# Rescheduling of a hand-synchronised post-LN transformer layer: PE slot order, DVE/Pool split of early and last-batch work, and PE clock-keeping matmuls

A Trainium2 kernel in raw Bass, reviewed for correctness before it was run.

## The reference

~~~python
import numpy as np
import jax
import jax.numpy as jnp
def _softmax(x, axis=-1):
    return jax.nn.softmax(x, axis=axis)
def _gelu(x):
    return jax.nn.gelu(x, approximate=True)
def _silu(x):
    return jax.nn.silu(x)
def _sigmoid(x):
    return jax.nn.sigmoid(x)
def _layernorm(x, axis=-1, eps=1e-05):
    m = jnp.mean(x, axis=axis, keepdims=True)
    v = jnp.var(x, axis=axis, keepdims=True)
    return (x - m) / jnp.sqrt(v + eps)
def _scatter_add(tgt, idx, src, axis=0):
    return tgt.at[idx].add(src)
def _segment_sum(src, seg, n):
    return jax.ops.segment_sum(src, seg, n)
kernel_name = 'mk_seq_postln_d1_jaxref_r8_ff2d49'
def setup_inputs(seed: int=0):
    np.random.seed(seed)
    _w = jnp.asarray
    def _L0_attn_setup():
        import jax, jax.numpy as jnp
        import numpy as np
        B, S, D = (2, 256, 256)
        H, G = (16, 4)
        HD = D // H
        KV = HD * G
        key = jax.random.key(seed)
        ks = jax.random.split(key, 5)
        scale = 1.0 / np.sqrt(D)
        return {'x': jax.random.normal(ks[0], (B, S, D), dtype=jnp.float32), 'Wqkv': jax.random.normal(ks[1], (D, D + 2 * KV), dtype=jnp.float32) * scale, 'bqkv': jax.random.normal(ks[2], (D + 2 * KV,), dtype=jnp.float32) * 0.01, 'Wout': jax.random.normal(ks[3], (D, D), dtype=jnp.float32) * scale, 'bout': jax.random.normal(ks[4], (D,), dtype=jnp.float32) * 0.01}
    _L0_attn_in = _L0_attn_setup()
    def _L0_ffn_setup():
        import jax, jax.numpy as jnp
        import numpy as np
        GROUP_SIZE = 64
        def ternary_quant(w_fp32, g=GROUP_SIZE):
            w = w_fp32.astype(jnp.bfloat16)
            w_g = w.reshape(-1, g)
            scale = jnp.clip(jnp.mean(jnp.abs(w_g), axis=-1, keepdims=True), 1e-08, None)
            q = jnp.clip(jnp.round(w_g / scale), -1, 1)
            w_hat = (q * scale).reshape(w.shape)
            return w + jax.lax.stop_gradient(w_hat - w)
        def rms_norm(x):
            eps = jnp.finfo(x.dtype).eps.astype(jnp.float32)
            xf = x.astype(jnp.float32)
            inv = jax.lax.rsqrt(jnp.mean(xf * xf, axis=-1, keepdims=True) + eps)
            return (xf * inv).astype(x.dtype)
        key = jax.random.key(seed)
        k1, k2, k3 = jax.random.split(key, 3)
        B, S, D = (2, 256, 256)
        H = 4 * D
        x = jax.random.normal(k1, (B, S, D), dtype=jnp.float32).astype(jnp.bfloat16)
        w_gate_up = jax.random.normal(k2, (2 * H, D), dtype=jnp.float32) * 0.02
        w_proj = jax.random.normal(k3, (D, H), dtype=jnp.float32) * 0.02
        return {'x': x, 'w_gate_up': w_gate_up, 'w_proj': w_proj}
    _L0_ffn_in = _L0_ffn_setup()
    _d = {'L0_attn_x': _L0_attn_in['x'], 'L0_attn_Wqkv': _L0_attn_in['Wqkv'], 'L0_attn_bqkv': _L0_attn_in['bqkv'], 'L0_attn_Wout': _L0_attn_in['Wout'], 'L0_attn_bout': _L0_attn_in['bout'], 'L0_ffn_w_gate_up': _L0_ffn_in['w_gate_up'], 'L0_ffn_w_proj': _L0_ffn_in['w_proj']}
    _x0 = _d['L0_attn_x']
    _d['L0_attn_x'] = jax.random.normal(jax.random.fold_in(jax.random.key(seed), 1), (16, 256, 256), dtype=_x0.dtype)
    del _x0
    return _d
def reference(L0_attn_x, L0_attn_Wqkv, L0_attn_bqkv, L0_attn_Wout, L0_attn_bout, L0_ffn_w_gate_up, L0_ffn_w_proj):
    def _L0_attn_ref(x, Wqkv, bqkv, Wout, bout):
        import jax, jax.numpy as jnp
        import numpy as np
        B, S, D = (2, 256, 256)
        H, G = (16, 4)
        HD = D // H
        KV = HD * G
        b, s, _ = x.shape
        qkv = x @ Wqkv + bqkv
        q, k, v = jnp.split(qkv, [D, D + KV], axis=-1)
        q = q.reshape(b, s, H, HD)
        k = jnp.tile(k.reshape(b, s, G, HD), (1, 1, H // G, 1))
        v = jnp.tile(v.reshape(b, s, G, HD), (1, 1, H // G, 1))
        scores = jnp.einsum('bqhd,bkhd->bhqk', q, k) / HD
        prob = jax.nn.softmax(scores, axis=-1)
        out = jnp.einsum('bhqk,bkhd->bqhd', prob, v).reshape(b, s, D)
        return out @ Wout + bout
    def _L0_ffn_ref(x, w_gate_up, w_proj):
        import jax, jax.numpy as jnp
        import numpy as np
        GROUP_SIZE = 64
        def ternary_quant(w_fp32, g=GROUP_SIZE):
            w = w_fp32.astype(jnp.bfloat16)
            w_g = w.reshape(-1, g)
            scale = jnp.clip(jnp.mean(jnp.abs(w_g), axis=-1, keepdims=True), 1e-08, None)
            q = jnp.clip(jnp.round(w_g / scale), -1, 1)
            w_hat = (q * scale).reshape(w.shape)
            return w + jax.lax.stop_gradient(w_hat - w)
        def rms_norm(x):
            eps = jnp.finfo(x.dtype).eps.astype(jnp.float32)
            xf = x.astype(jnp.float32)
            inv = jax.lax.rsqrt(jnp.mean(xf * xf, axis=-1, keepdims=True) + eps)
            return (xf * inv).astype(x.dtype)
        wq_gu = ternary_quant(w_gate_up)
        gu = jnp.einsum('bsd,hd->bsh', x, wq_gu)
        gate, up = jnp.split(gu, 2, axis=-1)
        h = jax.nn.silu(gate) * up
        hn = rms_norm(h)
        wq_p = ternary_quant(w_proj)
        return jnp.einsum('bsh,dh->bsd', hn, wq_p)
    x = L0_attn_x
    x = _layernorm(x + _L0_attn_ref(x, L0_attn_Wqkv, L0_attn_bqkv, L0_attn_Wout, L0_attn_bout), axis=-1)
    x = _layernorm(x + _L0_ffn_ref(x, L0_ffn_w_gate_up, L0_ffn_w_proj), axis=-1)
    return x
_drawn_inputs = setup_inputs
def setup_inputs(seed=0):
    import zlib
    import numpy as np
    out = dict(_drawn_inputs(seed))
    spreads = {}
    factors = {'L0_attn_bqkv': 5.485, 'L0_attn_bout': 5.462}
    for name, (base, spread) in spreads.items():
        noise = np.random.default_rng([zlib.crc32(name.encode()), seed]).standard_normal(out[name].shape)
        drawn = base * np.exp(spread * noise) if base else spread * noise
        out[name] = jnp.asarray(drawn.astype(out[name].dtype))
    for name, factor in factors.items():
        out[name] = (out[name] * factor).astype(out[name].dtype)
    return out
~~~

## The kernel before

This version passed the check below.

Parts that the change does not touch are left out, as marked.

~~~python
from contextlib import ExitStack
import concourse.bass as bass
from concourse import mybir
ALU = mybir.AluOpType
ACT = mybir.ActivationFunctionType
AX = mybir.AxisListType
F32 = mybir.dt.float32
F32R = mybir.dt.float32r
BF16 = mybir.dt.bfloat16
P = 128
B, S, D = 16, 256, 256
H, G, HD = 16, 4, 16
KV = G * HD
F = 4 * D
TT = S // P
DT = D // P
FT = F // P
Q_GROUP = 64
BLOCK = 32
LN_EPS = 1e-5
RMS_EPS = 2.0 ** -23
SLOTS = 8
LOAD_X = 0
X_T = 1
PROJ_Q = 2
PROJ_K = 4
SAVE_Q = 2
STACK_QK = 3
STACK_REST = 8
MAX0 = 9
PROJ_V = 7
SHIFT_T = (13, 17)
EXP0 = 15
PV0 = 16
PV_NORM = (20, 24)
PV_BACK = (21, 25)
LOAD_RES = 22
ADD_BOUT = 24
PROJ_O = 26
# ... lines 40 to 43 left out
Y_COPY = 40
TWO_BANKS = SLOTS * (B - 1) + EXP0 + SLOTS
SUM_SQ = 40
LN2_STATS = 42
LN2_APPLY = 48
STORE = 50
X_HIGH = 1
Q_COPY = 2
Q_LOW = 2
V_COPY = 7
SHIFT_SPLIT = (13, 17)
O_ADD = 26
RSTD1 = 27
X1_HIGH = 29
X1_LOW = 30
GATE0 = 31
H0 = 31
H_HIGH0 = 32
H_LOW0 = 32
MEAN_SQ = 40
INV = 40
RSTD2 = 44
SHORT_ORDER = ("max0", "q", "max1", "sq", "k", "shift0", "o", "shift1", "v", "x", "x1")
SHORT_OFFSET = {"v": PROJ_V, "x": X_T, "q": PROJ_Q, "shift0": SHIFT_T[0], "shift1": SHIFT_T[1],
                "o": PROJ_O, "k": PROJ_K, "x1": X1_T, "sq": SUM_SQ}
SHORT_USES = [(m, name) for m in range(SLOTS) for name in SHORT_ORDER
              if name not in SHORT_OFFSET or SHORT_OFFSET[name] % SLOTS == m]
BANK_TABLE = {0: {"max0": 2, "max1": 1, "sq": 0},
              1: {"max0": 0, "max1": 2, "x": 0, "shift1": 1},
              2: {"max0": 2, "max1": 0, "q": 1, "o": 2},
              3: {"max0": 2, "max1": 1},
              4: {"max0": 0, "max1": 2, "k": 1},
              5: {"max0": 2, "max1": 1, "shift0": 0, "x1": 2},
              6: {"max0": 0, "max1": 1},
              7: {"max0": 0, "max1": 1, "v": 0}}
BANK = {(m, name): BANK_TABLE[m][name] for m, name in SHORT_USES}
W_READ = (1, 2, 3, 5, 8, 10, 12, 14, 16, 18, 20, 22)
W_MAKE = 1
W_TURN = (5, 8, 9, 10, 12, 14, 16, 18, 20, 22, 24, 26)
W_LATER = 9
CLOCK_FROM, CLOCK_TO = 2, 30
W_POOL_FROM = 4
LAST = SLOTS * B + STORE
LATE = SLOTS * (B + 1)
LOOP_FROM, BODY = 64, 2 * SLOTS
LOOPS = (SLOTS * B - LOOP_FROM) // BODY
def first_head(c):
    return 8 * (c // 4) + c % 4
def quadrant(g, i):
    return 2 * (g % 2) + i
class Step:
    def __init__(self, b, s, it):
        self.b, self.s, self.it = b, s, it
        self.par = b % 2
    def count(self, per, extra):
        v = per * self.b + extra
        assert self.it is None or v > 0
        return v if self.it is None else self.it * (2 * per) + v
    def count2(self, per, extra):
        v = per * (self.b // 2) + extra
        assert self.it is None or v > 0
        return v if self.it is None else self.it * per + v
    def seq(self):
        return self.b if self.it is None else self.it * 2 + self.b
class Slot:
    def __init__(self, t, it=None):
        self.t, self.it = t, it
    def once(self, offset):
        if (self.t - offset) % SLOTS:
            return None
        return self.chunk(offset)
    def chunk(self, offset):
        b, s = divmod(self.t - offset, SLOTS)
        if self.it is None and not 0 <= b < B:
            return None
        return Step(b, s, self.it)
def wait(eng, sem, value):
    if isinstance(value, int):
        if value > 0:
            eng.wait_ge(sem, value)
    else:
        eng.wait_ge(sem, value)
def run_slots(eng, slot):
    for t in range(LOOP_FROM):
        slot(Slot(t))
    with eng.Fori(0, LOOPS) as it:
        for t in range(BODY):
            slot(Slot(LOOP_FROM + t, it))
    for t in range(LOOP_FROM + BODY * LOOPS, LAST):
        slot(Slot(t))
def keys(n):
    if n.it is None and n.t == PROJ_Q:
        return Step(0, 0, None)
    st = n.once(PROJ_K)
    return st if st and (st.it is not None or st.b) else None
def late(n):
    return n.it is None and n.t >= LATE
def sums_on_dve(st):
    return st.it is None and st.b == B - 1
def previous_use(slot, position, uses):
    for back in range(slot.t + 1):
        earlier = Slot(slot.t - back, slot.it)
        for use in sorted(uses, key=lambda u: -u[1]):
            st = earlier.once(use[0])
            if st and (back or use[1] < position):
                return st, use
    return None
def postln_layer(nc, x, Wqkv, bqkv, Wout, bout, w_gate_up, w_proj, out):
    ctx = ExitStack()
    with ctx:
        def sb(name, shape, dt=F32):
            return ctx.enter_context(nc.sbuf_tensor(name, shape, dt))
        def ps(name, shape, dt=F32):
            return ctx.enter_context(nc.psum_tensor(name, shape, dt))
        def sem(name):
            return ctx.enter_context(nc.semaphore(name))
        NGU = 2 * F // P
        wgu_raw = sb("wgu_raw", [P, NGU, D])
        wp_raw = sb("wp_raw", [P, DT, F])
        PW = 2 * D
        PG = PW // Q_GROUP
# ... lines 165 to 191 left out
        q_dram = nc.dram_tensor("q_dram", [2, 2, D, S], F32)
        k_dram = nc.dram_tensor("k_dram", [2, 2, KV, S], F32)
        SROWS = 4 * HD
        PAD = SROWS + 1
        XROWS = PAD + 2
# ... lines 197 to 202 left out
        NB = S // BLOCK
# ... lines 204 to 283 left out
        for r in range(0, NGU, 2):
            pieces.append((wgu_raw[:, r:r + 2, :],
                           w_gate_up.rearrange("(t p) d -> p t d", p=P)[:, r:r + 2, :], [a * D + k * P for k in range(DT) for a in range(2)],
                           wguT[:, :, r * P:(r + 2) * P]))
        for k in range(0, FT, 2):
            pieces.append((wp_raw[:, :, k * P:(k + 2) * P],
                           w_proj.rearrange("(t p) d -> p t d", p=P)[:, :, k * P:(k + 2) * P], [r * 2 * P + a * P for a in range(2) for r in range(DT)],
                           wpT[:, k:k + 2, :]))
        turn_banks = (ffn_ps, down_ps)
        def alternate(n, st):
            return n.it is None and n.t >= TWO_BANKS and st.s % 2 == 1
        def gate_up_bank(n, st, half):
            return exp_ps[:, half, 0:S] if alternate(n, st) else ffn_ps[:, half, :]
        def piece(n, later):
            return W_READ.index(n.t - later) if n.it is None and n.t - later in W_READ else None
        def turned_piece(n, later):
            return W_TURN.index(n.t - later) if n.it is None and n.t - later in W_TURN else None
        def w_dve_count(c):
            return 3 * min(c, W_POOL_FROM) + max(c - W_POOL_FROM, 0)
        def w_pool_count(c):
            return 2 * min(c, W_POOL_FROM) + 4 * max(c - W_POOL_FROM, 0)
        block = ctx.enter_context(nc.Block())
        @block.sync
        def _(sp):
            sp.dma_start(xn[:, 0], x[0].rearrange("(t p) d -> p t d", p=P)).then_inc(x_loaded[0], 16)
            sp.dma_start(xn[:, 1], x[1].rearrange("(t p) d -> p t d", p=P)).then_inc(x_loaded[1], 16)
            for c in range(W_LATER):
                sp.dma_start(pieces[c][0], pieces[c][1]).then_inc(w_loaded[c], 16)
            def sp_wait(semaphore, value):
                wait(sp, semaphore, value)
                if not isinstance(value, int):
                    sp.sem_inc(sp_waited, 1)
            def stack_queries(st, half):
                for c in range(4):
                    sp.dma_start(
                        q_st[c * HD:(c + 1) * HD, st.par, half * H // 2:(half + 1) * H // 2].bitcast(F32),
                        q_dram[st.par, c // 2, half * D // 2:(half + 1) * D // 2].rearrange("(h d) t -> d h t", d=HD)
                    ).then_inc(q_stacked[half][st.par], 16)
            def stack_keys(st):
                sp_wait(k_saved[st.par], st.count2(16, 16))
                for c in range(4):
                    sp.dma_start(
                        k_st[c * HD:(c + 1) * HD, st.par].bitcast(F32),
                        k_dram[st.par, c % 2].rearrange("(g d) t -> d g t", d=HD)).then_inc(k_stacked[st.par], 16)
            def slot(n):
                if st := keys(n):
                    sp_wait(k_lo, st.count(1, 1))
                    sp_wait(k_stacked[st.par], st.count2(64, 0))
                    sp.dma_start(k_dram[st.par].rearrange("a p t -> p a t"), k_p[:].bitcast(F32)
# ... lines 333 to 345 left out
                if n.it is None and n.t == STACK_QK + 1:
                    for g in range(G):
                        for i in range(2):
                            at, row = BLOCK * quadrant(g, i) + HD * (g // 2), HD * (g + 4 * i)
                            sp.dma_start(wo[at:at + HD], Wout.rearrange("(h r) n -> r h n", h=2)[row:row + HD]
                                         ).then_inc(wo_loaded, 16)
                    sp.dma_start(bo[:], bout.partition_broadcast(P)).then_inc(wo_loaded, 16)
                    for c in range(W_LATER, len(pieces)):
                        sp.dma_start(pieces[c][0], pieces[c][1]).then_inc(w_loaded[c], 16)
# ... lines 355 to 383 left out
        def _(pe):
            def products(dst, lhs, rhs, start=True, stop=True):
                pairs = list(zip(lhs, rhs))
                for i, (a, b) in enumerate(pairs):
# ... lines 388 to 390 left out
            def turn_weights(c):
                pe.wait_ge(w_pool, w_pool_count(c + 1))
                if c >= 2:
                    pe.wait_ge(w_ev, c - 1)
                flat = w_hat[:, c % 4].rearrange("p g e -> p (g e)")
                for i, at in enumerate(pieces[c][2]):
                    last = pe.transpose(turn_banks[c % 2][:].rearrange("p a b -> p (a b)").bitcast(BF16)[:, i * P:(i + 1) * P],
                                        flat[:, at:at + P], ident_bf[:])
                last.then_inc(w_tr, 1)
            released_by = {"v": (v_copied, 1, 1), "x": (xT_copied, 1, 1), "q": (q_read, 1, 1), "shift0": (shift_split, 2, 1),
                           "shift1": (shift_split, 2, 2),
# ... lines 402 to 404 left out
            for (m, name), bank in BANK.items():
# ... lines 406 to 410 left out
                short_users[bank].append(use)
            def use_short(n, name):
                if found := previous_use(n, SHORT_ORDER.index(name), short_users[BANK[n.t % SLOTS, name]]):
                    st, (_, _, released, per, extra) = found
                    wait(pe, released, st.count(per, extra))
                return short(n, name)
            def max_scores(n, st, i):
                if i == 0 and st.s == 0:
                    wait(pe, k_stacked[st.par], st.count2(64, 64))
# ... lines 420 to 423 left out
                for t in range(TT):
                    last = pe.matmul(bank[:, t * S:(t + 1) * S], q_st[0:PAD, st.par, head, t * P:(t + 1) * P],
                                     k_st[0:PAD, st.par, st.s % 4, :], start=True, stop=True)
                last.then_inc(max_scored, 1)
            def exp_scores(st):
                wait(pe, shift_loaded[st.s // 4], st.count(32, 32))
                wait(pe, exp_done, st.count(8, st.s))
                for t in range(TT):
                    last = pe.matmul(exp_ps[:, t, :], k_st[:, st.par, st.s % 4, t * P:(t + 1) * P],
                                     q_st[:, st.par, first_head(st.s):first_head(st.s) + 5:4, :], start=True, stop=True)
                last.then_inc(exp_scored, 1)
            def gate_up(n, st):
                wait(pe, x1T_hi, st.count(1, 1))
                if st.it is None and st.b == 0 and st.s == 0:
                    pe.wait_ge(w_ev, len(pieces))
                if alternate(n, st) and n.t - SLOTS < TWO_BANKS and st.s == 1:
                    wait(pe, exp_done, SLOTS * B)
                wait(pe, h_done, st.count(8, st.s - 1 if n.it is None and n.t > TWO_BANKS else st.s))
                for a in range(2):
                    if a:
                        wait(pe, x1T_lo, st.count(1, 1))
                    for half in range(2):
                        c = half * F + st.s * P
                        first = a == 0 and (half == 0 or alternate(n, st))
                        for k in range(DT):
                            last = pe.matmul(gate_up_bank(n, st, half), wguT[:, k, c:c + P], x1T[a][:, st.par, k, :],
                                             start=first and k == 0, stop=a == 1 and k == DT - 1,
                                             skip_group_check=True)
                last.then_inc(ffn_made, 1)
            def down(st):
                wait(pe, h_lo, st.count(8, st.s + 1))
# ... lines 455 to 457 left out
                for t in range(TT):
                    for a in range(2):
                        last = pe.matmul(down_ps[:, t, :], h_p[a][:, st.s % 4, t * P:(t + 1) * P], wpT[:, st.s, :],
                                         start=(st.s == 0 and t == 0 and a == 0), stop=(st.s == FT - 1 and a == 1),
                                         skip_group_check=True)
                last.then_inc(down_done, 1)
            def times_v(st):
                wait(pe, exp_done, st.count(8, st.s + 1))
# ... lines 466 to 468 left out
                for t in range(TT):
                    for s in (st.s - 1, st.s):
                        for i in range(2):
                            r = 32 * quadrant(s % 4, i)
                            last = pe.matmul(pv_ps[r:r + 32, s % 4 // 2, :], v_ones[:, st.par, t, s % 4, :],
                                             probs[:, s % 4, t, i, :], start=(t == 0), stop=(t == TT - 1),
                                             tile_position=(0, r))
                last.then_inc(pv_done, 1)
            def turn(bank, src, done):
                for i, blk in enumerate(src):
                    last = pe.transpose(bank[:, i * P:(i + 1) * P], blk, ident[:])
                last.then_inc(done, 1)
            def turn_maxima(bank, st, half):
                wait(pe, max_taken, st.count(16, 8 * half + 8))
                pe.transpose(bank[0:H * TT // 2, 0:P], row_max[:, st.par, half * H:(half + 1) * H], ident[:]
                             ).then_inc(shift_turned, 1)
            def keep_clock(n, count):
                if n.it is not None or not CLOCK_FROM <= n.t < CLOCK_TO:
                    return
                turned = sum(at < n.t for at in W_TURN)
                if turned:
                    pe.wait_ge(w_ev, turned - 1)
                for _ in range(count):
                    pe.matmul(turn_banks[turned % 2][:, 0, 0:P], ident[:], ident[:], start=True, stop=True)
            def slot(n):
                if st := n.chunk(FFN0):
                    gate_up(n, st)
                if st := n.chunk(MAX0):
                    if st.it is None and st.b == 0 and st.s == 0:
                        pe.wait_ge(k_ones, 1)
                        pe.wait_ge(q_zeros[0], 1)
                        pe.wait_ge(q_zeros[1], 1)
                    max_scores(n, st, 0)
                if st := n.chunk(EXP0):
                    exp_scores(st)
                if st := n.once(PROJ_Q):
                    bank = use_short(n, "q")
                    wait(pe, xT_copied, st.count(1, 1))
                    if st.it is None and st.b == 0:
                        pe.wait_ge(wqkv_loaded, 16)
                    for m in range(DT):
                        last = products(bank[:, m * S:(m + 1) * S], [wqkv[:, k, m * P:(m + 1) * P] for k in range(DT)],
                                        [xT[:, k, :] for k in range(DT)])
                    last.then_inc(q_made, 1)
                if st := n.chunk(MAX0):
                    max_scores(n, st, 1)
                if (st := n.chunk(PV0)) and st.s % 2:
                    times_v(st)
                if st := n.once(SUM_SQ):
                    bank = use_short(n, "sq")
                    wait(pe, h_summed, st.count(FT - 1, FT - 1))
                    for t in range(TT):
                        last = pe.matmul(bank[:, t:t + 1], sq_sum[:, st.par, t * P:(t + 1) * P], ones[:],
                                         start=True, stop=True)
                    last.then_inc(sq_summed, 1)
                if st := keys(n):
                    bank = use_short(n, "k") if n.t > PROJ_Q else short(n, "k")
                    last = products(bank[:, 0:S], [wqkv[:, k, D:] for k in range(DT)],
                                    [xT[:, k, :] for k in range(DT)])
                    last.then_inc(k_made, 1)
                if st := n.once(SHIFT_T[0]):
                    bank = use_short(n, "shift0")
                    turn_maxima(bank, st, 0)
                if st := n.once(PROJ_O):
                    bank = use_short(n, "o")
                    wait(pe, att_turned, st.count(2, 2))
                    if st.it is None and st.b == 0:
                        pe.wait_ge(wo_loaded, 16 * (2 * G + 1))
                    for t in range(TT):
                        last = products(bank[:, t * D:(t + 1) * D], [attT[:, m, t * P:(t + 1) * P] for m in range(DT)],
                                        [wo[:, m, :] for m in range(DT)])
                    last.then_inc(o_made, 1)
                if st := n.once(SHIFT_T[1]):
                    bank = use_short(n, "shift1")
                    turn_maxima(bank, st, 1)
                keep_clock(n, 2)
                if st := n.once(PROJ_V):
                    bank = use_short(n, "v")
                    wait(pe, k_copied, st.count(1, 1))
                    turn(bank, [kv_f[:, t * P:(t + 1) * P] for t in range(TT)], v_made)
                keep_clock(n, 2)
                if st := n.chunk(DOWN0):
                    down(st)
                if st := n.once(X_T):
                    bank = use_short(n, "x")
                    wait(pe, x_loaded[st.par], st.count2(16, 16))
                    turn(bank, [xn[:, st.par, t, k * P:(k + 1) * P] for k in range(DT) for t in range(TT)], xT_made)
                if (c := turned_piece(n, 0)) is not None:
                    turn_weights(c)
                if st := n.once(X1_T):
                    bank = use_short(n, "x1")
                    wait(pe, x1_done, st.count(TT, TT))
                    turn(bank, [x1[:, st.par, t, k * P:(k + 1) * P] for k in range(DT) for t in range(TT)], x1_turned)
            run_slots(pe, slot)
        @block.scalar
        def _(act):
            act.dma_start(wqkv[:], Wqkv.rearrange("(t p) n -> p t n", p=P)).then_inc(wqkv_loaded, 16)
            with nc.allow_non_contiguous_dma("bias columns"):
                act.dma_start(bq[:], bqkv[0:D].rearrange("(t p) -> p t", p=P)).then_inc(bias_loaded, 16)
                act.dma_start(bkv[:], bqkv[D:].rearrange("(p o) -> p o", o=1)).then_inc(bias_loaded, 16)
            def read_weights(c):
                raw = pieces[c][0]
# ... lines 571 to 582 left out
            def slot(n):
# ... lines 584 to 594 left out
                if (c := turned_piece(n, 1)) is not None:
                    act.wait_ge(w_tr, c + 1)
                    high(pieces[c][3], turn_banks[c % 2][:].rearrange("p a b -> p (a b)").bitcast(BF16)[:, 0:4 * P]
                         .rearrange("p (k t) -> p k t", k=2)).then_inc(w_ev, 1)
                if st := n.chunk(EXP0):
                    wait(act, exp_scored, st.count(8, st.s + 1))
# ... lines 601 to 606 left out
                if st := n.once(Q_COPY):
                    if st.it is None and st.b == 0:
                        act.wait_ge(bias_loaded, 16 * 2)
                        act.activation(bq_s[:], bq[:], ACT.Identity, scale=1.0 / HD).then_inc(bq_scaled, 1)
                        act.wait_ge(bq_scaled, 1)
                    wait(act, q_made, st.count(1, 1))
                    wait(act, q_lo, st.count(1, 0))
                    for m in range(DT):
                        last = act.activation(q_f[:, m, :], short(n, "q")[:, m * S:(m + 1) * S], ACT.Identity,
                                              bias=bq_s[:, m:m + 1], scale=1.0 / HD)
                    last.then_inc(q_read, 1)
                    if st.it is not None or st.b > 0:
                        wait(act, q_saved[1 - st.par], Step(st.b - 1, 0, st.it).count2(16, 16))
                    wait(act, q_read, st.count(1, 1))
                    high(q_p[:, 0], q_f[:]).then_inc(q_copied, 1)
                if st := keys(n):
                    wait(act, k_made, st.count(1, 1))
                    wait(act, k_lo, st.count(1, 0))
                    wait(act, v_made, st.count(1, 0))
                    if st.it is not None or st.b > 0:
                        wait(act, k_saved[1 - st.par], Step(st.b - 1, 0, st.it).count2(16, 16))
                    act.activation(kv_f[:], short(n, "k")[:, 0:S], ACT.Identity, bias=bkv[:, 0:1])
                    act.activation(k_p[:, 0, :], short(n, "k")[0:KV, 0:S], ACT.Identity, bias=bkv[0:KV, 0:1]
                                   ).then_inc(k_copied, 1)
                if st := n.chunk(H_HIGH0):
                    wait(act, h_done, st.count(8, st.s + 1))
# ... lines 633 to 643 left out
                if st := n.once(X1_HIGH):
                    wait(act, x1_turned, st.count(1, 1))
                    wait(act, ffn_made, st.count(8, -8))
                    high(x1T[0][:, st.par], both(n, "x1")).then_inc(x1T_hi, 1)
                if st := n.once(Y_COPY):
                    wait(act, down_done, st.count(8, 8))
# ... lines 650 to 659 left out
        def _(dve):
            dve.memset(k_st[SROWS:XROWS].bitcast(F32), 1.0).then_inc(k_ones, 1)
            dve.memset(q_st[SROWS:PAD, 0].bitcast(F32), 0.0).then_inc(q_zeros[0], 1)
            def low(dst, src, hi):
                return dve.tensor_tensor(dst, src, hi.bitcast(F32), ALU.subtract)
            def both(n, name):
# ... lines 666 to 673 left out
            def shift_rows(n, st, half):
                src = short(n, f"shift{half}")[0:H * TT // 2, 0:P]
                hi, lo = shift_p[half]
                wait(dve, shift_turned, st.count(2, half + 1))
                wait(dve, shift_loaded[half], st.count(32, 0))
                dve.tensor_scalar(hi[:], src, -1.0, None, ALU.mult).then_inc(shift_hi, 1)
                wait(dve, shift_hi, st.count(2, half + 1))
                dve.scalar_tensor_tensor(lo[:], src, -1.0, hi[:].bitcast(F32), ALU.mult, ALU.subtract
                                         ).then_inc(shift_split, 1)
            def x1_low(n, st):
                wait(dve, x1T_hi, st.count(1, 1))
                low(x1T[1][:, st.par], both(n, "x1"), x1T[0][:, st.par]).then_inc(x1T_lo, 1)
            def tern_weights(c):
                dve.wait_ge(w_act, 3 * c + 3)
                dve.tensor_reduce(w_sum[:], w_abs[:, c % 2], AX.X, ALU.add).then_inc(w_red, 1)
                dve.wait_ge(w_red, 3 * c + 1)
                dve.tensor_scalar(w_scale[:, c % 2], w_sum[:], 1.0 / Q_GROUP, 1e-8, ALU.mult, ALU.max).then_inc(w_red, 1)
                dve.wait_ge(w_red, 3 * c + 2)
                dve.tensor_scalar(w_half[:], w_scale[:, c % 2], 0.5, None, ALU.mult).then_inc(w_red, 1)
                dve.wait_ge(w_red, 3 * c + 3)
                if c >= 4:
                    dve.wait_ge(w_tr, c - 3)
                half = w_half[:].unsqueeze(2).broadcast_to([P, PG, Q_GROUP])
                scale = w_scale[:, c % 2].unsqueeze(2).broadcast_to([P, PG, Q_GROUP])
                hat = w_hat[:, c % 4]
                dve.tensor_tensor(hat, w_abs[:, c % 2], half, ALU.is_gt).then_inc(w_dve, 1)
                if c < W_POOL_FROM:
                    dve.wait_ge(w_dve, 3 * c + 1)
                    dve.tensor_tensor(hat, hat, scale, ALU.mult).then_inc(w_dve, 1)
                    dve.wait_ge(w_dve, 3 * c + 2)
                    dve.tensor_tensor(hat, hat, w_sign[:, c % 2], ALU.mult).then_inc(w_dve, 1)
            def slot(n):
                if st := n.chunk(MAX0):
                    take_maximum(n, st, 0)
                if st := n.once(LN2_STATS):
# ... lines 709 to 711 left out
                    for t in range(TT):
                        dve.scalar_tensor_tensor(r2[:, t, :], y_sb[:, t, :], inv[:, t:t + 1], x1[:, st.par, t, :],
                                                 ALU.mult, ALU.add).then_inc(r2_done, 1)
                    for t in range(TT):
                        wait(dve, r2_done, st.count(TT, t + 1))
# ... lines 717 to 723 left out
                if st := n.chunk(GATE0):
                    wait(dve, tanh_done, st.count(8, st.s + 1))
                    dve.scalar_tensor_tensor(gated[:, st.s % 2, :], tanh[:, st.s % 2, :], 1.0, gate_up_bank(n, st, 1),
                                             ALU.add, ALU.mult).then_inc(gated_done, 1)
                if st := n.chunk(H0):
                    wait(dve, gated_done, st.count(8, st.s + 1))
# ... lines 730 to 740 left out
                if (st := n.once(X1_LOW)) and not late(n):
                    x1_low(n, st)
                if st := n.chunk(MAX0):
                    take_maximum(n, st, 1)
                if (c := piece(n, W_MAKE)) is not None:
                    tern_weights(c)
                if st := n.once(SHIFT_SPLIT[1]):
                    shift_rows(n, st, 1)
                if st := n.once(MEAN_SQ):
                    wait(dve, sq_summed, st.count(1, 1))
                    dve.tensor_scalar(ms[:], short(n, "sq")[:, 0:TT], 1.0 / F, 4.0 * RMS_EPS, ALU.mult, ALU.add
                                      ).then_inc(ms_done, 1)
                for half in range(2):
                    if st := n.once(PV_NORM[half]):
                        wait(dve, pv_done, st.count(4, 2 * half + 2))
                        wait(dve, att_done, st.count(2, half))
                        dve.transpose(pvT[:], pv_ps[:].rearrange("p g t -> p (g t)")).then_inc(pv_turned, 1)
                        wait(dve, pv_turned, st.count(2, half + 1))
                        dve.reciprocal(den_r[:], pvT[:].rearrange("p (n e) -> p n e", e=BLOCK)[:, :, HD]
                                       ).then_inc(den_done, 1)
                    if st := n.once(PV_BACK[half]):
                        wait(dve, att_done, st.count(2, half + 1))
                        wait(dve, o_made, st.count(1, 0))
                        dve.transpose(attT[:, half, :], attB[:]).then_inc(att_turned, 1)
                if st := n.once(V_COPY):
                    wait(dve, v_made, st.count(1, 1))
                    wait(dve, pv_done, st.count(4, -4))
                    v = short(n, "v")[:, 0:TT * P].rearrange("p (t r g d) -> p t r g d", t=TT, r=2, g=G)
                    for t in range(TT):
                        last = dve.tensor_copy(v_ones[:, st.par, t, :, 0:HD], v[:, t, 1])
                    last.then_inc(v_copied, 1)
                if st := n.once(O_ADD):
                    wait(dve, o_made, st.count(1, 1))
                    wait(dve, bout_added, st.count(1, 1))
                    wait(dve, x1_done, st.count(TT, 0))
                    dve.tensor_tensor(r1[:], both(n, "o"), res[:, st.par], ALU.add).then_inc(r1_done, 1)
# ... lines 777 to 785 left out
        def _(pool):
            pool.memset(ident[:], 0.0).then_inc(consts_made, 1)
            pool.memset(ones[:], 1.0)
            pool.memset(minus_half[:], -0.5)
# ... lines 790 to 792 left out
            pool.wait_ge(consts_made, 1)
            pool.affine_select(out=ident[:], in_=ident[:], compare_op=ALU.not_equal, fill=1.0, base=0,
                               pattern=[[-1, P]], channel_multiplier=1).then_inc(consts_made, 1)
            pool.wait_ge(consts_made, 2)
            pool.tensor_copy(ident_bf[:], ident[:]).then_inc(consts_made, 1)
            pool.wait_ge(consts_made, 3)
            pool.memset(q_st[SROWS:PAD, 1].bitcast(F32), 0.0).then_inc(q_zeros[1], 1)
            pool.wait_ge(q_zeros[1], 1)
            def rsqrt(dst, src, done):
                pool.tensor_tensor(dst, src, minus_half[:], ALU.pow).then_inc(done, 1)
            def slot(n):
                for half in range(2):
                    if st := n.once(PV_BACK[half]):
                        wait(pool, den_done, st.count(2, half + 1))
                        wait(pool, att_turned, st.count(2, half))
                        pool.tensor_tensor(
                            attB[:].rearrange("p (b g d) -> p g b d", b=NB, g=2),
                            pvT[:].rearrange("p (g b e) -> p g b e", g=2, b=NB)[:, :, :, 0:HD],
                            den_r[:].rearrange("p (g b) -> p g b", g=2).unsqueeze(3).broadcast_to([P, 2, NB, HD]),
                            ALU.mult).then_inc(att_done, 1)
                if st := n.chunk(H_LOW0):
                    wait(pool, h_hi, st.count(8, st.s + 1))
                    wait(pool, down_done, st.count(8, st.s - 3))
                    pool.tensor_tensor(h_p[1][:, st.s % 4, :], h_f[:, st.s % 2, :],
                                       h_p[0][:, st.s % 4, :].bitcast(F32), ALU.subtract).then_inc(h_lo, 1)
                    if st.s and not sums_on_dve(st):
                        wait(pool, h_squared, st.count(8, st.s + 1))
                        wait(pool, h_summed, st.count(FT - 1, st.s - 1))
                        pool.tensor_tensor(sq_sum[:, st.par, :], sq_sum[:, st.par, :], h_sq[:, st.s % 2, :], ALU.add
                                           ).then_inc(h_summed, 1)
                if st := n.once(RSTD1):
                    wait(pool, var1_done, st.count(TT, TT))
                    pool.tensor_tensor(ve1[:], mv1[:, :, 1], ln_eps[:], ALU.add).then_inc(ve1_done, 1)
                    wait(pool, ve1_done, st.count(1, 1))
                    rsqrt(rstd1[:], ve1[:], rstd1_done)
                    wait(pool, rstd1_done, st.count(1, 1))
                    pool.tensor_tensor(mean1[:], mv1[:, :, 0], minus_one[:], ALU.mult).then_inc(mean1_done, 1)
                    wait(pool, mean1_done, st.count(1, 1))
                    pool.tensor_tensor(shift1[:], mean1[:], rstd1[:], ALU.mult).then_inc(shift1_done, 1)
                if st := n.once(INV):
                    wait(pool, ms_done, st.count(1, 1))
                    rsqrt(inv[:], ms[:], inv_done)
                if st := n.once(Q_LOW):
                    wait(pool, q_copied, st.count(1, 1))
                    pool.tensor_tensor(q_p[:, 1], q_f[:], q_p[:, 0].bitcast(F32), ALU.subtract).then_inc(q_lo, 1)
                if st := keys(n):
                    wait(pool, k_copied, st.count(1, 1))
                    pool.tensor_tensor(k_p[:, 1, :], kv_f[0:KV, :], k_p[:, 0, :].bitcast(F32), ALU.subtract
                                       ).then_inc(k_lo, 1)
                if (c := piece(n, W_MAKE)) is not None:
                    pool.wait_ge(w_dve, w_dve_count(c + 1))
                    hat = w_hat[:, c % 4]
                    if c >= W_POOL_FROM:
                        scale = w_scale[:, c % 2].unsqueeze(2).broadcast_to([P, PG, Q_GROUP])
                        pool.tensor_tensor(hat, hat, scale, ALU.mult).then_inc(w_pool, 1)
                        pool.wait_ge(w_pool, w_pool_count(c) + 1)
                        pool.tensor_tensor(hat, hat, w_sign[:, c % 2], ALU.mult).then_inc(w_pool, 1)
                        pool.wait_ge(w_pool, w_pool_count(c) + 2)
                    pool.tensor_tensor(hat, hat, w_bf[:, c % 2], ALU.subtract).then_inc(w_pool, 1)
                    pool.wait_ge(w_pool, w_pool_count(c + 1) - 1)
                    pool.tensor_tensor(hat, hat, w_bf[:, c % 2], ALU.add).then_inc(w_pool, 1)
                if st := n.once(RSTD2):
# ... lines 855 to 858 left out
                    wait(pool, rstd2_done, st.count(1, 1))
                    pool.tensor_tensor(mean2[:], mv2[:, :, 0], minus_one[:], ALU.mult).then_inc(mean2_done, 1)
                    wait(pool, mean2_done, st.count(1, 1))
                    pool.tensor_tensor(shift2[:], mean2[:], rstd2[:], ALU.mult).then_inc(shift2_done, 1)
                if st := n.once(ADD_BOUT):
                    if st.it is None and st.b == 0:
                        pool.wait_ge(wo_loaded, 16 * (2 * G + 1))
                    wait(pool, res_loaded[st.par], st.count2(16, 16))
                    for t in range(TT):
                        last = pool.tensor_tensor(res[:, st.par, t, :], res[:, st.par, t, :], bo[:], ALU.add)
                    last.then_inc(bout_added, 1)
            run_slots(pool, slot)
_INS = ["L0_attn_x", "L0_attn_Wqkv", "L0_attn_bqkv", "L0_attn_Wout", "L0_attn_bout", "L0_ffn_w_gate_up",
        "L0_ffn_w_proj"]
def kernel(**inputs):
# ... lines 874 to 879 left out
    for name in _INS:
        a = _np.ascontiguousarray(inputs[name])
        arrays[f"in_{name}_dram"] = a
        args.append(nc.dram_tensor(f"in_{name}_dram", a.shape, _mybir.dt.from_np(a.dtype), kind="ExternalInput").ap())
    out = nc.dram_tensor("out_0_dram", (B, S, D), _mybir.dt.float32, kind="ExternalOutput").ap()
# ... lines 885 to 888 left out
~~~

## The change

The change shortens the pipeline's fill and tail. For the first two batches and the last one, the attention normalisation multiply moves from Pool to DVE. The low half of the keys moves to DVE for the first three batches. On PE, both score maxima now come ahead of the Q and output projections, and a longer run of dummy matmuls at slot 8 keeps the array clock warm.

~~~diff
--- before.py
+++ after.py
@@ -62,9 +62,9 @@
 H_LOW0 = 32
 MEAN_SQ = 40
 INV = 40
 RSTD2 = 44
-SHORT_ORDER = ("max0", "q", "max1", "sq", "k", "shift0", "o", "shift1", "v", "x", "x1")
+SHORT_ORDER = ("max0", "max1", "q", "o", "sq", "k", "shift0", "shift1", "v", "x", "x1")
 SHORT_OFFSET = {"v": PROJ_V, "x": X_T, "q": PROJ_Q, "shift0": SHIFT_T[0], "shift1": SHIFT_T[1],
                 "o": PROJ_O, "k": PROJ_K, "x1": X1_T, "sq": SUM_SQ}
 SHORT_USES = [(m, name) for m in range(SLOTS) for name in SHORT_ORDER
               if name not in SHORT_OFFSET or SHORT_OFFSET[name] % SLOTS == m]
@@ -81,8 +81,9 @@
 W_MAKE = 1
 W_TURN = (5, 8, 9, 10, 12, 14, 16, 18, 20, 22, 24, 26)
 W_LATER = 9
 CLOCK_FROM, CLOCK_TO = 2, 30
+CLOCK_WAIT, CLOCK_LONG = 8, 18
 W_POOL_FROM = 4
 LAST = SLOTS * B + STORE
 LATE = SLOTS * (B + 1)
 LOOP_FROM, BODY = 64, 2 * SLOTS
@@ -139,8 +140,12 @@
 def late(n):
     return n.it is None and n.t >= LATE
 def sums_on_dve(st):
     return st.it is None and st.b == B - 1
+def product_on_pool(st):
+    return st.it is not None or 2 <= st.b < B - 1
+def low_keys_on_pool(st):
+    return st.it is not None or st.b >= 3
 def previous_use(slot, position, uses):
     for back in range(slot.t + 1):
         earlier = Slot(slot.t - back, slot.it)
         for use in sorted(uses, key=lambda u: -u[1]):
@@ -301,8 +306,14 @@
         def w_dve_count(c):
             return 3 * min(c, W_POOL_FROM) + max(c - W_POOL_FROM, 0)
         def w_pool_count(c):
             return 2 * min(c, W_POOL_FROM) + 4 * max(c - W_POOL_FROM, 0)
+        def normalised(eng):
+            return eng.tensor_tensor(
+                attB[:].rearrange("p (b g d) -> p g b d", b=NB, g=2),
+                pvT[:].rearrange("p (g b e) -> p g b e", g=2, b=NB)[:, :, :, 0:HD],
+                den_r[:].rearrange("p (g b) -> p g b", g=2).unsqueeze(3).broadcast_to([P, 2, NB, HD]),
+                ALU.mult).then_inc(att_done, 1)
         block = ctx.enter_context(nc.Block())
         @block.sync
         def _(sp):
             sp.dma_start(xn[:, 0], x[0].rearrange("(t p) d -> p t d", p=P)).then_inc(x_loaded[0], 16)
@@ -500,8 +511,10 @@
                         pe.wait_ge(q_zeros[1], 1)
                     max_scores(n, st, 0)
                 if st := n.chunk(EXP0):
                     exp_scores(st)
+                if st := n.chunk(MAX0):
+                    max_scores(n, st, 1)
                 if st := n.once(PROJ_Q):
                     bank = use_short(n, "q")
                     wait(pe, xT_copied, st.count(1, 1))
                     if st.it is None and st.b == 0:
@@ -509,10 +522,17 @@
                     for m in range(DT):
                         last = products(bank[:, m * S:(m + 1) * S], [wqkv[:, k, m * P:(m + 1) * P] for k in range(DT)],
                                         [xT[:, k, :] for k in range(DT)])
                     last.then_inc(q_made, 1)
-                if st := n.chunk(MAX0):
-                    max_scores(n, st, 1)
+                if st := n.once(PROJ_O):
+                    bank = use_short(n, "o")
+                    wait(pe, att_turned, st.count(2, 2))
+                    if st.it is None and st.b == 0:
+                        pe.wait_ge(wo_loaded, 16 * (2 * G + 1))
+                    for t in range(TT):
+                        last = products(bank[:, t * D:(t + 1) * D], [attT[:, m, t * P:(t + 1) * P] for m in range(DT)],
+                                        [wo[:, m, :] for m in range(DT)])
+                    last.then_inc(o_made, 1)
                 if (st := n.chunk(PV0)) and st.s % 2:
                     times_v(st)
                 if st := n.once(SUM_SQ):
                     bank = use_short(n, "sq")
@@ -528,17 +548,8 @@
                     last.then_inc(k_made, 1)
                 if st := n.once(SHIFT_T[0]):
                     bank = use_short(n, "shift0")
                     turn_maxima(bank, st, 0)
-                if st := n.once(PROJ_O):
-                    bank = use_short(n, "o")
-                    wait(pe, att_turned, st.count(2, 2))
-                    if st.it is None and st.b == 0:
-                        pe.wait_ge(wo_loaded, 16 * (2 * G + 1))
-                    for t in range(TT):
-                        last = products(bank[:, t * D:(t + 1) * D], [attT[:, m, t * P:(t + 1) * P] for m in range(DT)],
-                                        [wo[:, m, :] for m in range(DT)])
-                    last.then_inc(o_made, 1)
                 if st := n.once(SHIFT_T[1]):
                     bank = use_short(n, "shift1")
                     turn_maxima(bank, st, 1)
                 keep_clock(n, 2)
@@ -554,8 +565,12 @@
                     wait(pe, x_loaded[st.par], st.count2(16, 16))
                     turn(bank, [xn[:, st.par, t, k * P:(k + 1) * P] for k in range(DT) for t in range(TT)], xT_made)
                 if (c := turned_piece(n, 0)) is not None:
                     turn_weights(c)
+                if n.it is None and n.t == CLOCK_WAIT:
+                    pe.wait_ge(w_ev, 1)
+                    for _ in range(CLOCK_LONG):
+                        pe.matmul(turn_banks[0][:, 0, 0:P], ident[:], ident[:], start=True, stop=True)
                 if st := n.once(X1_T):
                     bank = use_short(n, "x1")
                     wait(pe, x1_done, st.count(TT, TT))
                     turn(bank, [x1[:, st.par, t, k * P:(k + 1) * P] for k in range(DT) for t in range(TT)], x1_turned)
@@ -682,8 +697,12 @@
                                          ).then_inc(shift_split, 1)
             def x1_low(n, st):
                 wait(dve, x1T_hi, st.count(1, 1))
                 low(x1T[1][:, st.par], both(n, "x1"), x1T[0][:, st.par]).then_inc(x1T_lo, 1)
+            def turn_attention(st, half):
+                wait(dve, att_done, st.count(2, half + 1))
+                wait(dve, o_made, st.count(1, 0))
+                dve.transpose(attT[:, half, :], attB[:]).then_inc(att_turned, 1)
             def tern_weights(c):
                 dve.wait_ge(w_act, 3 * c + 3)
                 dve.tensor_reduce(w_sum[:], w_abs[:, c % 2], AX.X, ALU.add).then_inc(w_red, 1)
                 dve.wait_ge(w_red, 3 * c + 1)
@@ -757,12 +776,18 @@
                         dve.transpose(pvT[:], pv_ps[:].rearrange("p g t -> p (g t)")).then_inc(pv_turned, 1)
                         wait(dve, pv_turned, st.count(2, half + 1))
                         dve.reciprocal(den_r[:], pvT[:].rearrange("p (n e) -> p n e", e=BLOCK)[:, :, HD]
                                        ).then_inc(den_done, 1)
-                    if st := n.once(PV_BACK[half]):
-                        wait(dve, att_done, st.count(2, half + 1))
-                        wait(dve, o_made, st.count(1, 0))
-                        dve.transpose(attT[:, half, :], attB[:]).then_inc(att_turned, 1)
+                        if not product_on_pool(st):
+                            wait(dve, den_done, st.count(2, half + 1))
+                            wait(dve, att_turned, st.count(2, half))
+                            normalised(dve)
+                            turn_attention(st, half)
+                    if (st := n.once(PV_BACK[half])) and product_on_pool(st):
+                        turn_attention(st, half)
+                if (st := keys(n)) and not low_keys_on_pool(st):
+                    wait(dve, k_copied, st.count(1, 1))
+                    low(k_p[:, 1, :], kv_f[0:KV, :], k_p[:, 0, :]).then_inc(k_lo, 1)
                 if st := n.once(V_COPY):
                     wait(dve, v_made, st.count(1, 1))
                     wait(dve, pv_done, st.count(4, -4))
                     v = short(n, "v")[:, 0:TT * P].rearrange("p (t r g d) -> p t r g d", t=TT, r=2, g=G)
@@ -801,16 +826,12 @@
             def rsqrt(dst, src, done):
                 pool.tensor_tensor(dst, src, minus_half[:], ALU.pow).then_inc(done, 1)
             def slot(n):
                 for half in range(2):
-                    if st := n.once(PV_BACK[half]):
+                    if (st := n.once(PV_BACK[half])) and product_on_pool(st):
                         wait(pool, den_done, st.count(2, half + 1))
                         wait(pool, att_turned, st.count(2, half))
-                        pool.tensor_tensor(
-                            attB[:].rearrange("p (b g d) -> p g b d", b=NB, g=2),
-                            pvT[:].rearrange("p (g b e) -> p g b e", g=2, b=NB)[:, :, :, 0:HD],
-                            den_r[:].rearrange("p (g b) -> p g b", g=2).unsqueeze(3).broadcast_to([P, 2, NB, HD]),
-                            ALU.mult).then_inc(att_done, 1)
+                        normalised(pool)
                 if st := n.chunk(H_LOW0):
                     wait(pool, h_hi, st.count(8, st.s + 1))
                     wait(pool, down_done, st.count(8, st.s - 3))
                     pool.tensor_tensor(h_p[1][:, st.s % 4, :], h_f[:, st.s % 2, :],
@@ -834,9 +855,9 @@
                     rsqrt(inv[:], ms[:], inv_done)
                 if st := n.once(Q_LOW):
                     wait(pool, q_copied, st.count(1, 1))
                     pool.tensor_tensor(q_p[:, 1], q_f[:], q_p[:, 0].bitcast(F32), ALU.subtract).then_inc(q_lo, 1)
-                if st := keys(n):
+                if (st := keys(n)) and low_keys_on_pool(st):
                     wait(pool, k_copied, st.count(1, 1))
                     pool.tensor_tensor(k_p[:, 1, :], kv_f[0:KV, :], k_p[:, 0, :].bitcast(F32), ALU.subtract
                                        ).then_inc(k_lo, 1)
                 if (c := piece(n, W_MAKE)) is not None:
~~~

## The check

The check is the build for the chip, then a run in the instruction-level simulator with its race detector on. The run must end, and the outputs must be finite and agree with the reference within bounds. The ways it can end:

A. it passes
B. a data race: two accesses to the same memory (SBUF, PSUM or DRAM) that nothing orders, a PSUM bank conflict among them
C. a semaphore race: a wait that different increments can meet, or an increment or clear that is not ordered with a wait and can change what the wait sees
D. deadlock or hang: instructions wait on each other for ever, whether the build finds the cycle, the simulator stops, or the run times out
E. NaN or inf turns up in an output or on the way
F. wrong values: finite, but they differ from the reference by more than the check allows
G. a read of memory that was never written or still holds another tile's data, or an access out of bounds
H. the build refuses the kernel: no space, an operand or instruction that the hardware rules do not allow, or a check of the builder such as low-precision accumulation
I. the chip stops the program with an error

## The review, before the run

**PSUM short banks.** `SHORT_ORDER` must match PE's issue order, because `previous_use` derives each bank wait from it. PE now issues max0, exp, max1, q, o, PV, sq, k, shift0, shift1, v, down, x, x1, which matches the tuple.
- `q` and `o` occur only at slot residue 2, and `sq` only at residue 0. The only real swap is therefore max1 with q at residue 2.
- The banks there are max0:2, max1:0, q:1, o:2.
- max1 finds `x` of the slot before in bank 0 and waits on `xT_copied`. q finds shift1 in bank 1. o finds max0 of its own slot and waits for that maximum to be taken.
- max0 at residue 3 finds o as the latest user of bank 2. When o is out of range it falls back to max0. Safe.

**attB, pvT, den_r, attT.** `product_on_pool` is false for b = 0, 1 and 15, and true in the loop. The loop's `PV_NORM` steps begin at b = 5 (half 1) and b = 6 (half 0), and t = 128 onward is unrolled again. Every half is therefore made once.
- On DVE, `den_done` covers den_r and `att_turned` (2b+half) covers the previous read of attB.
- `att_done` covers the new attB, and `o_made` ≥ b covers attT. The explicit same-engine waits matter, because the Trainium skill (VectorE: DVE Perf Modes) says the DRAIN does not protect a read after write.
- Handover at b = 2: Pool waits `den_done` ≥ 5 and `att_turned` ≥ 4, so DVE has finished with attB.
- Handover at b = 15: DVE waits `att_done` ≥ 30 before it overwrites pvT, so Pool's last product has landed.

**Two incrementers on one semaphore.**
- `att_done` goes 1–4 from DVE, 5–30 from Pool and 31–32 from DVE. The waits above order each handover.
- `k_lo` goes 1–3 from DVE and the rest from Pool. Pool's b = 3 step needs `k_copied` ≥ 4, and ACT issues that copy only after `wait(act, k_lo, st.count(1, 0))`, which is 3. No increment can overtake another. `h_summed` appears to have had the same split already, through `sums_on_dve`.

**k_p and kv_f.** ACT waits for `k_lo`, `v_made` and the previous `k_saved` before writing. DVE waits `k_copied`. This is the protection Pool had.

**Deadlock.** DVE now blocks on `k_copied` at t = 2, 12 and 20, and SP then waits on DVE through `k_lo`.
- t = 2: DVE first needs `w_act` ≥ 3, which ACT supplies at t = 1. `k_copied` needs PE at t = 2, which does not need DVE at t = 2.
- t = 12: PE's k uses bank 1, last used by max1 at t = 11, and DVE has already taken that maximum.
- t = 20: DVE first needs `pv_done` ≥ 2, from PE at t = 19. That sits behind the s = 4 exp scores and `shift_loaded[1]`. The old path reached the same dependency through ACT's exp at t = 20, so SP gains no new cycle.
- b = 1 turns attention at t = 28 with `o_made` ≥ 1, made at t = 26. b = 15 at t = 140 needs `o_made` ≥ 15, made at t = 138.

**Clock matmuls.** At t = 8 PE has turned piece 1 into `turn_banks[1]`. It then waits `w_ev` ≥ 1, so ACT has read piece 0 out of `turn_banks[0]` (at t = 6), and writes that bank. Piece 2 at t = 9 uses the same bank in PE order under the same wait. ACT may read piece 1 meanwhile, but in another bank. The Trainium skill (PSUM — Partial Sum Buffer) puts collisions within a bank and quadrant, so this is clear.

**Operands and numerics.** `normalised` has three free dimensions with a step-0 broadcast, unchanged from Pool's instruction. All operands are in SBUF and start at partition 0. `low` uses the same fp32 subtraction and float32r destination as before. No new uninitialised read appears.

**Least trusted place.** The Pool/DVE handovers of `att_done` and `k_lo` deserve the least trust, above all b = 14 to 15 and b = 2 to 3. The numbers close both. What remains is the omitted lines, which the change does not touch.

Chances: A 89%, B 3%, C 2%, D 3%, E 0.5%, F 1%, G 0.5%, H 1%, I 0%.

Forecast: A

## The result

The version passed the check. It also gave the right result on a Trainium2 chip.

## An earlier try

An earlier version of this change failed with a data race:

~~~text
PsumBankConflict: PSUM bank conflict (core 0): Activation READ(down_ps) and the earlier PE WRITE(down_ps) both use PSUM bank 3, partitions 0-31, and nothing orders them: the earlier instruction is PE instruction #66 and engine Activation is only synchronized with PE instructions through #48. Two engines may not access one 2048-byte PSUM bank within the same 32-partition quadrant at the same time, reads included and whether or not their bytes overlap (here partitions 0-127 on PE and 0-127 on Activation): the bank is one single-ported RAM per partition and the hardware does not arbitrate. On trn2 the NEFF runs to completion and NRT reports TRAINIUM_NC_ERROR_TYPE_PSUM_COLLISION (NRT_EXEC_COMPLETED_WITH_ERR, code 1004), a colliding read can return corrupted data and a colliding Activation or DVE write is mostly dropped; measured for every pairing of a PE write, an Activation read or write and a DVE read or write in one block, clean across quadrants and across banks. Order the two with a semaphore wait, or put them on different banks. (neuron-cc's scheduler fences such pairs, in a pass concourse does not run; Tile serializes the accesses to each PSUM bank.)
[cut]
~~~

From that version to this one:

~~~diff
--- before.py
+++ after.py
@@ -561,19 +561,21 @@
                 if st := n.chunk(DOWN0):
                     down(st)
                 if st := n.once(X_T):
                     bank = use_short(n, "x")
                     wait(pe, x_loaded[st.par], st.count2(16, 16))
                     turn(bank, [xn[:, st.par, t, k * P:(k + 1) * P] for k in range(DT) for t in range(TT)], xT_made)
                 if (c := turned_piece(n, 0)) is not None:
                     turn_weights(c)
                 if n.it is None and n.t == CLOCK_WAIT:
-                    keep_clock(n, CLOCK_LONG)
+                    pe.wait_ge(w_ev, 1)
+                    for _ in range(CLOCK_LONG):
+                        pe.matmul(turn_banks[0][:, 0, 0:P], ident[:], ident[:], start=True, stop=True)
                 if st := n.once(X1_T):
                     bank = use_short(n, "x1")
                     wait(pe, x1_done, st.count(TT, TT))
                     turn(bank, [x1[:, st.par, t, k * P:(k + 1) * P] for k in range(DT) for t in range(TT)], x1_turned)
             run_slots(pe, slot)
         @block.scalar
         def _(act):
             act.dma_start(wqkv[:], Wqkv.rearrange("(t p) n -> p t n", p=P)).then_inc(wqkv_loaded, 16)
             with nc.allow_non_contiguous_dma("bias columns"):
~~~

## Which parts matter

Each of these was run through the same check:

- the change without its part at lines 504 to 514 (from `if st := n.once(PROJ_Q):`) of the kernel before: deadlocked ("DeadlockException: Deadlock detected! / simulate(): machine quiescent with 20 timeline(s) still parked — deadlock: /   core 0 I-1051: parked on DeviceAcquire { device: Engine { engine: PE, component: WAIT_STAGE }, role: OTHER, parts: DeviceParts { mask: 65535, mode: 0 } }")
- the change without its part at lines 686 to 764 (from `def tern_weights(c):`) of the kernel before: deadlocked ("DeadlockException: Deadlock detected! / simulate(): machine quiescent with 22 timeline(s) still parked — deadlock: /   core 0 I-4041: parked on SemWait { wait: SyncWait { sync_type: semaphore, id: 130, ant_name: Some("xT_made"), wait_mode: sem_ge_imm, wait_value: Some(2), wait_reg: None }, receive_overhead_ns: 4 }")

## Why

**Clock matmuls at slot 8.** This is the one place an earlier try got wrong. That try called `keep_clock(n, CLOCK_LONG)` after `turn_weights(c)`.
- Inside `keep_clock`, `turned = sum(at < n.t for at in W_TURN)` counts only slots strictly earlier. `W_TURN` begins 5, 8, so at t = 8 it gives 1.
- The wait became `w_ev` ≥ 0, which holds nothing back, and the target became `turn_banks[1]`, which is `down_ps`.
- `turn_weights(1)` had just been issued in the same slot. It had filled `down_ps` and raised `w_tr` to 2, which releases ACT's read of that bank.

The tool reported exactly that pair: an Activation READ(down_ps) against a PE WRITE(down_ps). ACT was synchronized through PE #48 and the write was #66, a gap of 18, equal to `CLOCK_LONG`.

The two older `keep_clock(n, 2)` calls stand before `turn_weights` in the slot, where the strict comparison is right. The same helper is off by one piece after it.

The passing version spells it out. `pe.wait_ge(w_ev, 1)` means ACT has read piece 0 out of `turn_banks[0]`, and the matmuls write only that bank. ACT may read piece 1 from the other bank meanwhile. Piece 2 reuses `turn_banks[0]` later in PE order and waits `w_ev` ≥ 1 as well.

**Low half of the keys.** Pool skips b < 3 through `low_keys_on_pool`, and DVE takes those batches. The run without the DVE part (lines 686 to 764), which also drops DVE's attention product, deadlocked.
- There nothing raises `k_lo` for b = 0, so SP stays at `sp_wait(k_lo, st.count(1, 1))`, which stands ahead of the `k_dram` store.
- PE at t = 9 runs `max_scores(n, st, 0)` early in the slot and waits for `k_stacked`, which that store feeds. The `X_T` transpose for b = 1 stands later in the same slot, so `xT_made` never reaches 2.
- The printed stall is a wait for `xT_made` ≥ 2. The waiting engine's code is left out, so the chain is read from the code.

In the full change the handover is ordered. ACT waits `k_lo` ≥ 3 before its b = 3 copies, and Pool's b = 3 subtraction waits `k_copied` ≥ 4. DVE's third increment therefore precedes Pool's first.

**Attention product.** DVE makes b = 0, 1 and 15; Pool makes the rest.
- At b = 2 Pool waits `att_turned` ≥ 4, so DVE has finished reading `attB`.
- At b = 15 DVE waits `att_done` ≥ 30 before overwriting `pvT`, so Pool's last product has landed.
- Within and between halves DVE keeps explicit waits on itself for `den_done`, `att_turned` and `att_done`. Dropping the `den_done` wait, or the `att_done` wait in `turn_attention`, would leave a same-engine read after write unordered; the `att_turned` wait guards a write after a read of `attB` (not run).

**PE order and `SHORT_ORDER`.** At residue 2 the banks are max0:2, max1:0, q:1, o:2. The only pair sharing a bank is max0 and o, and max0 comes first in both tuples. As far as the printed code shows, the old tuple would give the same waits with this table (not run).

The run without lines 504 to 514 does not test the order. That part inserts the early `PROJ_O` block while another removes the late one, so without it `o_made` is never raised. DVE's `O_ADD` then waits `o_made` ≥ 1 for ever, and the deadlock follows. The printed line names only a parked PE instruction.

**Not settled.** No run isolates the `SHORT_ORDER` edit, the b = 15 case of `product_on_pool`, or any single wait in the handovers. No timing is shown.

## On a chip

A simulator pass leaves open whether the 18 matmuls at slot 8 really keep the PE clock up, since the Trainium skill (TensorE: Matmul & The Clock Gate) says the gate watches a free-running activity window whose phase varies from run to run; that affects speed, not values. For values little is left open here, because the stated chip run gave the right result.

## The review in hindsight

The forecast was right. The step that mattered was "At t = 8 PE has turned piece 1 into `turn_banks[1]`. It then waits `w_ev` ≥ 1, so ACT has read piece 0 out of `turn_banks[0]`". It fixed which piece lay in which bank after `turn_weights`, and that is the fact the earlier try got wrong. It also checked the next piece turned into that bank, piece 2 at t = 9.

The handover counts for `k_lo` and `att_done` hold when recomputed. The deadlock of the run without the DVE part fits this: the code then has no producer of `k_lo` for b = 0.

One real flaw is the ranking. The review named the Pool/DVE handovers as the least trusted place, while the one failed try shown failed at the clock matmuls, which it treated as a late item.

It also said `SHORT_ORDER` "must match PE's issue order" and named the one swap, max1 with q. It listed their banks, 0 and 1, but did not draw the conclusion that the tuple edit changes no wait in this table.

## What to carry to other kernels

When a helper picks a bank or a wait from a count of "work issued so far", recompute that count at every place the helper is called: a strict comparison that is right before the producer in a slot is off by one after it. Filler matmuls need the same ordering against PSUM readers as real ones. When work moves from one engine to another, check that the two predicates are exact complements for every batch, because a missing producer can appear as a deadlock several engines away from it.
